# A change to a kernel

A Trainium2 kernel in raw Bass. Each change is traced through the code before it is run; then its result is given, and at the end why.

## The inputs

The reference program's inputs, by name, type and shape:

~~~text
x: float32 [64, 64, 256]
cond_1024: float32 [64, 256]
mask_Bx1x1xS_ff0: float32 [64, 1, 1, 64]
L0_cond_c_attn_w: float32 [256, 768]
L0_cond_c_attn_b: float32 [768]
L0_cond_c_proj_w: float32 [256, 256]
L0_cond_c_proj_b: float32 [256]
L0_cond_uk_w: float32 [256, 256]
L0_cond_uk_b: float32 [256]
L0_cond_uv_w: float32 [256, 256]
L0_cond_uv_b: float32 [256]
L0_attn_Wq: float32 [256, 256]
L0_attn_bq: float32 [256]
L0_attn_Wk: float32 [256, 256]
L0_attn_bk: float32 [256]
L0_attn_Wv: float32 [256, 256]
L0_attn_bv: float32 [256]
L0_attn_gamma: float32 [256]
L0_attn_beta: float32 [256]
L0_cond2_Wx: float32 [256, 1024]
L0_cond2_Wh: float32 [256, 1024]
L0_cond2_b: float32 [1024]
L0_ffn_w_gate: float32 [704, 256]
L0_ffn_w_up: float32 [704, 256]
L0_ffn_w_down: float32 [256, 704]
~~~

## The kernel

This version passes the check below. Parts that the changes do not touch are left out, as marked.

~~~python
from contextlib import ExitStack
import concourse.bass as bass
from concourse import mybir
from concourse.alu_op_type import AluOpType as ALU
F32 = mybir.dt.float32
F16 = mybir.dt.float16
BF16 = mybir.dt.bfloat16
ACT = mybir.ActivationFunctionType
AX = mybir.AxisListType
B = 64
S = 64
D = 256
H = 16
HD = D // H
FF = 704
BLK = 16
P = 128
C = D // P
NT = B * S // P
KEYS = S + 1
# ... lines 21 to 27 left out
BIAS_C = sum(n for _, n, _ in BIASES)
W_A = 32.0
W_P = 32.0
W_L = 16.0
# ... lines 32 to 45 left out
class Tile:
    def __init__(self, loop, b):
        self.loop, self.b, self.parity = loop, b, b % 2
    def number(self):
        return self.b if self.loop is None else self.loop * 2 + self.b
    def pair(self):
        return self.b // 2 if self.loop is None else self.loop + self.b // 2
    def count(self, nth=1, per=1, back=0):
        c = per * (self.b - back) + nth
        return c if self.loop is None else self.loop * (2 * per) + c
    def pair_count(self, back=0):
        c = 16 * (self.b // 2 - back + 1)
        return c if self.loop is None else self.loop * 16 + c
def after(eng, sem, value):
    if isinstance(value, int) and value <= 0:
        return
    eng.wait_ge(sem, value)
def pipeline(eng, depth, step, first=4):
    last = NT - 2
    def at(n):
        step([Tile(None, n - k) if 0 <= n - k < NT else None for k in range(depth)])
    for n in range(first):
        at(n)
    with eng.Fori(0, (last - first) // 2) as loop:
        for odd in range(2):
            step([Tile(loop, first + odd - k) for k in range(depth)])
    for n in range(last, NT + depth - 1):
# ... lines 73 to 77 left out
class Fp4:
    STEPS = 6
    SCALED = 4
    def __init__(self, sb, name, n, room=None, small=None):
        self.n = n
        self.amax, self.inverse = small or (sb(f"{name}_amax", [P, n // BLK]), sb(f"{name}_inverse", [P, n // BLK]))
        self.scale = sb(f"{name}_scale", [P, n // BLK])
        self.value, self.magnet = room or (sb(f"{name}_value", [P, n]), sb(f"{name}_magnet", [P, n], BF16))
    def magnitude(self, act, n):
        return act.activation(self.magnet[:, 0:n], self.value[:, 0:n], ACT.Abs, scale=MAGIC)
    def round(self, dve, src, n, work, count, magnet_ready, ready_count, steps=range(1, STEPS + 1)):
# ... lines 89 to 91 left out
        run = {
            1: lambda: dve.tensor_reduce(self.amax[:, 0:nb], src, AX.X, ALU.max, apply_absolute_value=True),
            2: lambda: dve.tensor_scalar(self.scale[:, 0:nb], self.amax[:, 0:nb], 1.0 / 6.0, 1e-12, ALU.mult, ALU.max),
            3: lambda: dve.reciprocal(self.inverse[:, 0:nb], self.scale[:, 0:nb]),
            4: lambda: dve.scalar_tensor_tensor(out=blocks(self.value, n), in0=src, scalar=NUDGE,
                                                in1=spread(self.inverse, n), op0=ALU.mult, op1=ALU.mult),
            5: lambda: dve.scalar_tensor_tensor(out=v, in0=mag, scalar=1.25 * MAGIC, in1=v, op0=ALU.max, op1=ALU.subtract),
            6: lambda: dve.scalar_tensor_tensor(out=v, in0=mag, scalar=1.25 * MAGIC, in1=v, op0=ALU.max, op1=ALU.subtract),
        }
        for k in steps:
            if k > 1:
                dve.wait_ge(work, count(k - 1))
            if k == self.SCALED + 1:
                dve.wait_ge(magnet_ready, ready_count)
            run[k]().then_inc(work, 1)
def build(nc, inp, out):
    with ExitStack() as ctx:
        program(nc, ctx, inp, out)
def program(nc, ctx, inp, out):
    (x, cond, mask, attn_w, attn_b, proj_w, proj_b, uk_w, uk_b, uv_w, uv_b, wq, bq, wk, bk, wv, bv,
     gamma, beta, lstm_wx, lstm_wh, lstm_b, w_gate, w_up, w_down, x_columns) = inp
    def sb(name, shape, dt=F32):
        return ctx.enter_context(nc.sbuf_tensor(name, shape, dt))
    def sem(name):
        return ctx.enter_context(nc.semaphore(name))
    pair01 = ctx.enter_context(nc.psum_tensor("bank01", [P, 2 * 512], F32))
    bank2 = ctx.enter_context(nc.psum_tensor("bank2", [P, 512], F32))
    bank = [pair01[:, 0:512], pair01[:, 512:1024], bank2[:, :]]
    wide = ctx.enter_context(nc.psum_tensor("bank345", [P, 3 * 512], F32))
    bank += [wide[:, 512 * i:512 * i + 512] for i in range(3)]
    pair67 = ctx.enter_context(nc.psum_tensor("bank67", [P, 2 * 512], F32))
    bank += [pair67[:, 0:512], pair67[:, 512:1024]]
    o_ps = [bank[4 + e][:, 0:2 * (HD + 1) * (H // 2)].rearrange("p (h m n) -> p h m n", m=2, n=HD + 1) for e in range(2)]
    o_wide = wide[:, 512:1536].rearrange("p (e n) -> p e n", e=2)
    o_part = lambda m, n: o_wide[:, :, 0:2 * (HD + 1) * (H // 2)].rearrange("p e (h m n) -> p e h m n", m=2, n=HD + 1)[:, :, :, m, 0:n]
    o_total = o_wide[:, :, 0:2 * (HD + 1) * (H // 2)].rearrange("p e (h m n) -> p e h m n", m=2, n=HD + 1)[:, :, :, 0, HD]
    by_bank = lambda t: t.rearrange("p (e h) d -> p e h d", e=2)
    x_cols_pairs = x_columns.rearrange("(c p) (n r) -> n p c r", p=P, r=2 * P)
    x_pairs = x.rearrange("b s d -> (b s) d").rearrange("(n j p) d -> n p j d", j=2, p=P)
    mask_sides = mask.rearrange("(n e) u v s -> e n (u v s)", e=2)
    x1_dram = nc.dram_tensor("x1_rows", (B * S, D), F32, kind="Internal").ap()
    x1_tiles = x1_dram.rearrange("(n p) d -> n p d", p=P)
    x1_steps = x1_dram.rearrange("(b s) d -> s b d", s=S)
    out_steps = out.rearrange("b s d -> s b d")
    bias_dram = nc.dram_tensor("bias_rows", (3, 3 * D + 3 * D + G4), BF16, kind="Internal").ap()
    vimg_dram = nc.dram_tensor("image_values", (B, H * (HD + 1)), F32, kind="Internal").ap()
    vimg_sides = vimg_dram.rearrange("(n e) c -> e n c", e=2)
    ident = sb("ident", [P, P])
    ident16 = sb("ident16", [P, P], F16)
    head_mask = sb("head_mask", [P, P])
    head_col = sb("head_col", [P, P // HD])
    causal = sb("causal", [P, KEYS])
    ones_bf = sb("ones_bf", [96, P], BF16)
    neg_half = sb("neg_half", [P, 1])
    eps_ln = sb("eps_ln", [P, 1])
    x1T_all = sb("x1T16", [P, 2, C, B, S], F16)
    x1T16 = [x1T_all[:, i] for i in range(2)]
    x1T_room = [t.rearrange("p c b s -> p (c b s)").bitcast(F32) for t in x1T16]
    bias_cols = sb("bias_cols", [P, BIAS_C])
    bias_part = sb("bias_part", [P, 3, BIAS_C], BF16)
    bias_rows = sb("bias_rows_sb", [96, 6 * D], BF16)
    bias_bf = {"attn": bias_rows[:, 0:3 * D], "proj": bias_rows[:, 3 * D:4 * D], "kv2": bias_rows[:, 4 * D:6 * D],
               "lstm": sb("lstm_b_bf", [96, 2, 4, P], BF16)}
    attn16 = sb("attn16", [P, 2, C, 3 * D], F16)
    proj16 = sb("proj16", [P, 2, C, D], F16)
    lin16 = sb("lin16", [P, 2, C, 3 * D], F16)
    wx16 = sb("wx16", [P, 2, C, G4], F16)
    wh16 = sb("wh16", [P, 2, C, G4], F16)
    gu16 = sb("gu16", [P, 2, C, 2 * FF], F16)
    dn16 = sb("dn16", [P, 2, FFC, D], F16)
    img_wT = sb("img_wT", [P, C, 2 * D])
# ... lines 163 to 172 left out
    x_in = sb("x_in", [P, C, 2 * P])
# ... lines 174 to 177 left out
    vimg_in = sb("vimg_in", [P, 2, H, HD + 1])
    o_img = sb("o_img", [P, 2, H, HD + 1])
    add_mask = sb("add_mask", [P, NT, KEYS])
    prob = sb("prob", [P, H, KEYS])
    row_max = sb("row_max", [P, H])
    p16 = sb("p16", [P, H, 2, S], F16)
# ... lines 184 to 187 left out
    onT16 = sb("onT16", [P, 2, D], F16)
# ... lines 189 to 191 left out
    k2 = sb("k2", [P, D])
    v2 = sb("v2", [P, C, P + 2])
# ... lines 194 to 206 left out
    x_res = sb("x_res", [P, 2, D])
# ... lines 208 to 216 left out
    lstm_bias_rows = x_in.rearrange("p c r -> p (c r)")
# ... lines 218 to 225 left out
    xqT16 = sb("xqT16", [P, C, 2, P], F16)
    h_coarse = sb("h_coarse", [P, FF // BLK], BF16)
    h_fine = sb("h_fine", [P, FF // BLK])
    one_h = sb("one_h", [P, FF // BLK])
    hqT16 = sb("hqT16", [P, 2, 2, FFC, P], F16)
    ffn_room = sb("ffn_room", [P, 3 * FFC * D])
    at = 0
    ffn = []
    for n in (FF, FF, FF, FF, FFC * P, 2 * D, 2 * D):
        ffn.append(ffn_room[:, at:at + n])
        at += n
    gate_sig, silu, up_rows, hid, hq = ffn[0:5]
    hq_split = hq.bitcast(F16).rearrange("p (a n) -> p a n", a=2)
    x1_res, out_rows = [a.rearrange("p (q d) -> p q d", q=2) for a in ffn[5:7]]
    fp4_w = {k: Fp4(sb, f"w_{k}", FFC * D, (ffn_room[:, FFC * D * i:FFC * D * (i + 1)],
                                            hqT16[:, 0].rearrange("p a k n -> p (a k n)").bitcast(BF16)))
             for i, k in enumerate(FP4_JOBS)}
    names = """ident_zero v16_zero consts_pool consts_dve w_ps w_hi w_done bias_work bias_stored split_hi scaled_w ffn_ps ffn_hi ffn_done
        cond_ps img_ps img_work kimg_ps vimg_ready vimg_stored setup_done quant_w
        xT_hi xT_lo qk_ps qkv_ps qk_hi qk_again qk_split v_hi v_lo kimg_in
        mask_ready scores_ps masked max_ready shifted probs p_hi p_lo img_part pv_ps sp_passed pe_passed dve_passed
        o_copied o_seeded o_sums o_added o_norm onT_ps onT_hi onT_lo y_ps y_sb yT_ps yT_hi yT_lo q2_ps q2_sb kv2_ps k2_sb v2_sb
        kv_ps kv_masked ctx_ps den_ready den_inv ctx_div resid stats_ready mean_ready var_ready
        rstd_ready neg_ready offset_ready z_ready zg_ready xb_ready x1_ready x1_hi x1_lo x1T_in
        bias_in gates_ps sig_if sig_o tanh_g i_g cell_ready tanh_c h_ready h_hi h_lo
        hT_ps magnet_w magnet_x magnet_h up_sb quant_x xq_ready xq_hi xq_lo b_passed b_zero gate_ps up_ps gate_sig_ready gate_done hid_ready
        quant_h h_parts hq_hi hq_lo down_ps out_ready""".split()
    s = {name: sem(name) for name in names}
    x_loaded = sem("x_loaded")
    mask_loaded = sem("mask_loaded")
    vimg_loaded = sem("vimg_loaded")
    xres_loaded = sem("xres_loaded")
    hqT_in = [sem(f"hqT_in{i}") for i in range(2)]
    xqT_in = sem("xqT_in")
    x1_stored = [sem(f"x1_stored{i}") for i in range(2)]
    qkT_in = sem("qkT_in")
    pT_in = [sem(f"pT_in{e}") for e in range(2)]
    x1_loaded = [sem(f"x1_loaded{i}") for i in range(2)]
    out_stored = [sem(f"out_stored{i}") for i in range(2)]
    w_loaded = {k: sem(f"w_loaded_{k}") for k in ("img_b",) +
                ("attn", "proj", "wx", "wh", "wq", "wk", "wv", "uk", "uv", "gate", "up", "down", "small", "cond", "bias_cols", "lstm_rows",
                 "bias")}
    block = ctx.enter_context(nc.Block())
    rows = lambda w: w.rearrange("(c p) n -> p c n", p=P)
    JOBS = ["attn", "uk", "uv", "proj", "wq", "wk", "wv"]
    prob_room = prob[:, :, :].rearrange("p h k -> p (h k)")
    raw_of = {"attn": x1T_room[0][:, 0:6 * D], "proj": x1T_room[0][:, 6 * D:8 * D],
              "wq": x1T_room[0][:, 8 * D:10 * D], "wk": x1T_room[0][:, 10 * D:12 * D],
              "wv": x1T_room[0][:, 12 * D:14 * D], "wx": x1T_room[1][:, 0:2 * G4], "wh": x1T_room[1][:, 2 * G4:4 * G4],
              "uk": prob_room[:, 0:2 * D], "uv": prob_room[:, 2 * D:4 * D]}
    for k in FP4_JOBS:
        raw_of[k] = fp4_w[k].value
    def raw(k, c, n):
        return raw_of[k][:, 0:c * n].rearrange("p (c n) -> p c n", c=c)
    def units(k):
        if k in ("attn", "proj"):
            t, f, n = {"attn": (attn16, W_A, 3 * D), "proj": (proj16, W_P, D)}[k]
            return [([], raw(k, C, n), t[:, 0], t[:, 1], f)]
        found = []
        if k in ("wq", "wk", "wv", "uk", "uv"):
            src = raw(k, C, D)
            ps = lambda bk: bk.rearrange("p (c n) -> p c n", c=C)
            tr = lambda bk: [(ps(bk)[:, c, P * o:P * o + P], src[:, o, P * c:P * c + P]) for c in range(C) for o in range(C)]
            if k in ("uk", "uv"):
                at = D * ("uk", "uv").index(k)
                found.append((tr, ps, img_wT[:, :, at:at + D], None, 1.0))
            else:
                at = D * ("wq", "wk", "wv").index(k)
                found.append((tr, ps, lin16[:, 0, :, at:at + D], lin16[:, 1, :, at:at + D], W_L))
# ... lines 295 to 328 left out
    def unit_source(eng, k, u, i_ps):
        if i_ps is None:
# ... lines 331 to 334 left out
    def ffn_units(t4, place):
        return FFN_AT.get((t4.b, place), []) if t4 and t4.loop is None else []
    FFN_AT = {(NT - 2, "outer"): range(0, 2), (NT - 2, "heads"): range(2, 4), (NT - 1, "outer"): range(4, 6),
              (NT - 1, "ctx"): range(6, 8), (NT - 1, "mean"): range(8, 10), (NT - 1, "end"): range(10, 12)}
    SCALE_AT = {1: "down", 3: "gate", 5: "up"}
    parts3 = ((0, 0), (0, 1), (1, 0))
    def mask_count(t):
        c = 32 * (t.b // 2 + 1)
        return c if t.loop is None else t.loop * 32 + c
    def hold(eng, sem, value, passed):
        if isinstance(value, int) and value <= 0:
            return
        eng.wait_ge(sem, value)
        eng.sem_inc(s[passed], 1)
    def halves(t, e):
        return t[:, 8 * e:8 * e + 8].rearrange("p (r s) n -> p s r n", s=2)
    def out_count(t):
        c = 32 * (t.b // 2)
        return c if t.loop is None else t.loop * 32 + c
    def x_of(t):
        return x_in[:, :, P * t.parity:P * t.parity + P]
    def x_part(t, part):
        return xT16[:, t.parity, part, :].rearrange("p (c r) -> p c r", c=C)
# ... lines 358 to 360 left out
    def _(sp):
# ... lines 362 to 370 left out
        for (name, n, _), b in zip(BIASES, (attn_b, proj_b, bk, bv, lstm_b)):
# ... lines 372 to 375 left out
        sp.dma_start(img_b[:, 0:D], uk_b.partition_broadcast(B)).then_inc(w_loaded["img_b"], 16)
        sp.dma_start(img_b[:, D:2 * D], uv_b.partition_broadcast(B)).then_inc(w_loaded["img_b"], 16)
        sp.wait_ge(s["bias_work"], 8)
        at = 0
        for name, n, row in BIASES:
            sp.dma_start(bias_dram[:, row:row + P * n].rearrange("i (p c) -> p i c", c=n),
                         bias_part[:, :, at:at + n], allow_slow_non_contiguous=True).then_inc(s["bias_stored"], 16)
            at += n
        sp.dma_start(x_in[:, :, :], x_cols_pairs[0]).then_inc(x_loaded, 16)
        sp.dma_start(gamma_sb[:, :], gamma.partition_broadcast(P)).then_inc(small, 16)
        sp.dma_start(beta_sb[:, :], beta.partition_broadcast(P)).then_inc(small, 16)
        sp.dma_start(bq_sb[:, :], bq.rearrange("(c p) -> p c", p=P),
                     allow_slow_non_contiguous=True).then_inc(small, 16)
        sp.wait_ge(s["bias_stored"], 16 * len(BIASES))
        for i in range(3):
            sp.dma_start(bias_rows[32 * i:32 * i + 1, :], bias_dram[i:i + 1, 0:6 * D]).then_inc(w_loaded["bias"], 16)
            sp.dma_start(bias_bf["lstm"][32 * i:32 * i + 1, :, :, :],
                         bias_dram[i:i + 1, 6 * D:].rearrange("o (j h u) -> o h j u", j=4, h=2)).then_inc(w_loaded["bias"], 16)
        for b in range(2):
            sp.dma_start(add_mask[64 * b:64 * b + 64, :, 0:S], mask_sides[b].partition_broadcast(S)).then_inc(mask_loaded, 16)
        def late_loads():
            sp.dma_start(raw("down", C, FF), rows(w_down)).then_inc(w_loaded["down"], 16)
            sp.dma_start(raw("wx", C, G4), rows(lstm_wx)).then_inc(w_loaded["wx"], 16)
            sp.dma_start(raw("wh", C, G4), rows(lstm_wh)).then_inc(w_loaded["wh"], 16)
            sp.wait_ge(s["consts_dve"], 1)
            for k, w in (("gate", w_gate), ("up", w_up)):
                sp.dma_start(raw(k, FFC, D)[:, 0:FFC - 1, :],
                             w[0:P * (FFC - 1), :].rearrange("(c p) n -> p c n", p=P)).then_inc(w_loaded[k], 16)
                sp.dma_start(raw(k, FFC, D)[0:FFR, FFC - 1, :], w[P * (FFC - 1):FF, :]).then_inc(w_loaded[k], 16)
        def probs_turn(t, e):
            hold(sp, s["p_lo"], t.count(e + 1, 2), "sp_passed")
# ... lines 407 to 427 stand in the diff
                hold(sp, s["scores_ps"], t1.count(2, 2, back=1), "sp_passed")
                for b in range(2):
                    r = slice(64 * b, 64 * b + 64)
                    sp.dma_start_transpose(qkT[:, b, :, 0:S], qk16[r].rearrange("p h s d -> p (h s d)")).then_inc(qkT_in, 16)
                if t1.loop is None and t1.b == 0:
# ... lines 433 to 448 stand in the diff
            sp.dma_start(lstm_bias_rows[B * h:B * h + B, :].rearrange("p (j u) -> p j u", j=4),
                         lstm_b.rearrange("(j h u) -> h j u", j=4, h=2)[h].partition_broadcast(B)).then_inc(w_loaded["lstm_rows"], 16)
        for q in range(2):
            sp.wait_ge(x1_stored[q], 16 * NT // 2)
        def step(tiles):
            _, t2, _, t4, t5 = tiles
            if t4:
                q = t4.parity
                after(sp, s["out_ready"], t4.count(back=2))
                if t4.loop is None and t4.b == 0:
                    sp.wait_ge(s["ffn_done"], len(ffn_plan))
                    sp.wait_ge(s["b_zero"], 1)
                for e in range(2):
                    sp.dma_start(x1_res[64 * e:64 * e + 64, q, :], x1_steps[t4.number() * 2 + e]).then_inc(x1_loaded[q], 16)
            if t2:
                hold(sp, s["xq_lo"], t2.count(), "b_passed")
                hold(sp, s["up_ps"], t2.count(back=1), "b_passed")
                for c in range(C):
                    sp.dma_start_transpose(xqT16[:, c, :, :].rearrange("p a (e b) -> p (a e) b", e=2),
                                           xq_split[64 * c:64 * c + 64, :, :].rearrange("p a n -> p (a n)")).then_inc(xqT_in, 16)
            if t4:
                for a, ready in enumerate(("hq_hi", "hq_lo")):
                    hold(sp, s[ready], t4.count(), "b_passed")
                    hold(sp, s["down_ps"], t4.count(back=2), "b_passed")
                    sp.dma_start_transpose(hqT16[:, q, a], hq_split[:, a]).then_inc(hqT_in[a], 16)
            if t5:
                q = t5.parity
                sp.wait_ge(s["out_ready"], t5.count())
                for e in range(2):
                    sp.dma_start(out_steps[t5.number() * 2 + e], out_rows[64 * e:64 * e + 64, q, :]).then_inc(out_stored[q], 16)
        pipeline(sp, 5, step, first=6)
        for q in range(2):
            sp.wait_ge(out_stored[q], 16 * NT)
    @block.gpsimd
    def _(pool):
# ... lines 484 to 499 left out
        c = causal[0:S, 0:S]
        pool.affine_select(out=c, in_=c, compare_op=ALU.is_ge, fill=MASK_OUT * SCORE, base=0,
                           pattern=[[-1, S]], channel_multiplier=1).then_inc(s["ident_zero"], 1)
# ... lines 503 to 511 left out
            pool.tensor_tensor(prob[:, r, :], prob[:, r, :], row_max[:, r, None].to_broadcast([P, 8, KEYS]),
                               ALU.subtract).then_inc(s["shifted"], 1)
        def probs_lo(t, e):
            r = slice(8 * e, 8 * e + 8)
            pool.wait_ge(s["p_hi"], t.count(e + 1, 2))
            pool.tensor_tensor(p16[:, r, 1, :], prob[:, r, 0:S], p16[:, r, 0, :], ALU.subtract).then_inc(s["p_lo"], 1)
        def image_part(t, e):
            pool.wait_ge(s["probs"], t.count(e + 1, 2))
            if e == 0:
                pool.wait_ge(vimg_loaded, t.count(per=32, nth=32))
                after(pool, s["o_seeded"], t.count(back=2))
            weight = prob[:, 8 * e:8 * e + 8, S:KEYS].rearrange("p (s r) k -> p s r k", s=2)
            pool.tensor_tensor(halves(o_img[:, t.parity], e), halves(vimg_in[:, t.parity], e), weight.to_broadcast([P, 2, 4, HD + 1]),
                               ALU.mult).then_inc(s["img_part"], 1)
        def step(tiles):
            t1, t2, _, t4, t5 = tiles
            if t2:
                shift(t2, 0)
            if t1:
                after(pool, s["scores_ps"], t1.count(2, 2, back=1))
                pool.tensor_copy(qkT[:, :, H // 2:H, S:KEYS].rearrange("p b g o -> p g (b o)"),
                                 kimgT[:, :, bass.ds(t1.number() * 2, 2)]).then_inc(s["kimg_in"], 1)
            if t5:
                pool.wait_ge(s["mean_ready"], t5.count())
                after(pool, s["rstd_ready"], t5.count(back=1))
                after(pool, s["z_ready"], t5.count(back=1))
                pool.tensor_tensor(var_eps[:, :], mean_var[:, 1:2], eps_ln[:, :], ALU.add).then_inc(s["var_ready"], 1)
                pool.wait_ge(s["var_ready"], t5.count())
                pool.tensor_tensor(rstd[:, :], var_eps[:, :], neg_half[:, :], ALU.pow).then_inc(s["rstd_ready"], 1)
# ... lines 541 to 553 stand in the diff
                after(pool, x1_stored[t5.parity], t5.pair_count(back=1))
# ... lines 555 to 561 stand in the diff
                    k = SCALE_AT[t4.b]
                    f, n = FP4_JOBS.index(k), N_FP4[k]
                    pool.wait_ge(s["quant_w"], Fp4.STEPS * (f + 1))
                    pool.tensor_tensor(blocks(fp4_w[k].value, n), blocks(fp4_w[k].value, n), spread(fp4_w[k].scale, n),
                                       ALU.mult).then_inc(s["scaled_w"], 1)
                pool.wait_ge(s["ctx_div"], t4.count())
                pool.wait_ge(s["y_sb"], t4.count())
                after(pool, s["z_ready"], t4.count(back=1))
                pool.tensor_tensor(res_rows[:, :], ctx_rows[:, :], y_rows[:, t4.parity, :], ALU.add).then_inc(s["resid"], 1)
        pipeline(pool, 5, step, first=10)
        def step(tiles):
            t1, t2, _, t4 = tiles
            if t2:
                pool.wait_ge(s["quant_x"], t2.count(Fp4.STEPS, Fp4.STEPS))
                after(pool, s["xq_lo"], t2.count(back=1))
                pool.tensor_tensor(blocks(xq, D), blocks(fp4_x.value, D), spread(fp4_x.scale, D),
                                   ALU.mult).then_inc(s["xq_ready"], 1)
            if t4:
                pool.wait_ge(s["quant_h"], t4.count(2, Fp4.STEPS))
                after(pool, s["hq_hi"], t4.count(back=1))
                after(pool, s["hq_lo"], t4.count(back=1))
                pool.tensor_tensor(h_coarse[:, :], fp4_h.scale[:, :], one_h[:, :], ALU.mult).then_inc(s["h_parts"], 1)
                pool.wait_ge(s["h_parts"], t4.count(1, 2))
                pool.tensor_tensor(h_fine[:, :], fp4_h.scale[:, :], h_coarse[:, :], ALU.subtract).then_inc(s["h_parts"], 1)
                pool.wait_ge(s["quant_h"], t4.count(Fp4.STEPS, Fp4.STEPS))
                if t2:
                    pool.wait_ge(s["xq_lo"], t2.count())
                after(pool, hqT_in[0], t4.count(per=16, nth=16, back=1))
                pool.tensor_tensor(blocks(hq_split[:, 0], FF), blocks(fp4_h.value, FF), spread(h_coarse, FF),
                                   ALU.mult).then_inc(s["hq_hi"], 1)
                pool.wait_ge(s["h_parts"], t4.count(2, 2))
                after(pool, hqT_in[1], t4.count(per=16, nth=16, back=1))
# ... lines 594 to 599 left out
    def _(pe):
# ... lines 601 to 605 left out
        ps_units = [p for p in plan if p[3] is not None]
# ... lines 607 to 634 left out
        def bias(dst, name, lo, hi):
            pe.matmul(dst, ones_bf[:, :], bias_bf[name][:, lo:hi], start=True, stop=False, skip_group_check=True)
        def qk(t):
            pe.wait_ge(s["xT_lo"], t.count())
            if t.loop is None and t.b == 0:
# ... lines 640 to 645 left out
            product(bank[2], lambda a, c: xT16[:, t.parity, a, P * c:P * c + P], lambda b, c: attn16[:, b, c, 0:2 * D], False)\
                .then_inc(s["qk_ps"], 1)
        def v_twice(t, h):
# ... lines 649 to 652 left out
            for c in range(C):
                for a, b in parts3:
                    for copy in range(2):
                        last = pe.matmul(bank[3][64 * copy:64 * copy + 64, D * h:D * h + D],
                                         xT16[:, t.parity, a, P * c + 64 * h:P * c + 64 * h + 64], attn16[:, b, c, 2 * D:3 * D],
# ... lines 658 to 660 left out
        def scores(t, e):
            if e == 0:
                hold(pe, qkT_in, t.count(per=32, nth=32), "pe_passed")
                hold(pe, s["kimg_in"], t.count(), "pe_passed")
            hold(pe, s["masked"], t.count(e, 2), "pe_passed")
            for g in range(4):
                for b in range(2):
                    for side in range(2):
                        r, q = slice(64 * side, 64 * side + 64), slice(64 * b, 64 * b + 64)
                        last = pe.matmul(bank[side][q, KEYS * g:KEYS * g + KEYS], qkT[r, b, 4 * e + g, 0:S],
                                         qkT[r, b, H // 2 + 4 * e + g, 0:KEYS], start=True, stop=True, skip_group_check=True)
            last.then_inc(s["scores_ps"], 1)
        def attend(t, e):
            pe.wait_ge(pT_in[e], t.count(per=16, nth=16))
# ... lines 675 to 677 left out
            for side in range(2):
                for r in range(4):
                    for b in range(2):
                        q = slice(64 * b, 64 * b + 64)
                        last = pe.matmul(o_ps[e][q, 2 * r + side, :, :], pT[:, 8 * e + 4 * side + r, q],
                                         v16[:, t.parity, b, :, 8 * e + 2 * r + side, 0:HD + 1], start=True, stop=True,
# ... lines 684 to 690 left out
        def project(t):
            pe.wait_ge(s["onT_lo"], t.count())
            bias(bank[6][:, 0:D], "proj", 0, D)
            product(bank[6][:, 0:D], lambda a, c: onT16[:, a, P * c:P * c + P], lambda b, c: proj16[:, b, c, :],
                    False).then_inc(s["y_ps"], 1)
# ... lines 696 to 702 left out
        def linear_kv(t):
            bias(bank[6], "kv2", 0, 2 * D)
            product(bank[6], lambda a, c: yT16[:, a, P * c:P * c + P], lambda b, c: lin16[:, b, c, D:3 * D],
                    False).then_inc(s["kv2_ps"], 1)
        def outer(t):
            for q in ("k2_sb", "v2_sb", "q2_sb"):
                pe.wait_ge(s[q], t.count())
            for m in range(C):
                for b in range(2):
                    r = slice(64 * b, 64 * b + 64)
                    last = pe.matmul(bank[7 - b][:, (P + 2) * m:(P + 2) * (m + 1)], k2[r, P * m:P * m + P], v2[r, m, :],
                                     start=True, stop=True, skip_group_check=True)
            last.then_inc(s["kv_ps"], 1)
# ... lines 716 to 724 left out
        def ffn_transpose(t4, place):
            for i in ffn_units(t4, place):
                if i == 0:
                    pe.wait_ge(s["scaled_w"], len(FP4_JOBS))
                    pe.wait_ge(s["o_norm"], NT)
# ... lines 730 to 745 left out
        def lstm_products(t, e, chunks=range(C)):
            at = t.number() * 2 + e
# ... lines 748 to 762 left out
        def step(tiles):
            t1, t2, t3, t4, t5 = tiles
# ... lines 765 to 779 left out
            if t3:
                if t2:
                    pe.wait_ge(s["masked"], t2.count(2, 2))
                rows_transpose(t3, bank[0], o_rows[:, :, :].rearrange("p h d -> p (h d)"), "o_norm", "onT_ps")
# ... lines 784 to 795 left out
            if t3:
                rows_transpose(t3, bank[6][:, D:2 * D], y_rows[:, t3.parity, :], "y_sb", "yT_ps")
# ... lines 798 to 807 left out
        def gate_up(t, part):
            if part == 0:
                pe.wait_ge(xqT_in, t.count(per=32, nth=32))
# ... lines 811 to 818 left out
        def h_transpose(t, e):
            pe.wait_ge(s["h_ready"], t.count(e + 1, 2))
            pe.transpose(bank[6][:, P * e:P * e + P], h_rows[:, t.parity, e, :], ident[:, :]).then_inc(s["hT_ps"], 1)
        def down(t):
            dst = bank[7][:, 0:D]
            after(pe, s["out_ready"], t.count(back=1))
            for part, pairs in ((0, ((0, 0), (0, 1))), (1, ((1, 0),))):
                pe.wait_ge(hqT_in[part], t.count(per=16, nth=16))
                for k in range(FFC):
                    for a, m in pairs:
                        last = pe.matmul(dst, hqT16[:, t.parity, a, k, :], dn16[:, m, k, :], start=k == 0 and (a, m) == (0, 0),
                                         stop=k == FFC - 1 and a == 1, skip_group_check=True)
            last.then_inc(s["down_ps"], 1)
        pe.wait_ge(s["x1T_in"], 16 * NT)
        pe.wait_ge(s["ffn_done"], len(ffn_plan))
        lstm_products(Tile(None, 0), 0).then_inc(s["gates_ps"], 1)
        def step(tiles):
            t1, _, t3, _, t5 = tiles
# ... lines 837 to 851 left out
            if t1 and t1.b < NT - 1:
# ... lines 853 to 856 left out
            if t1 and t1.b < NT - 1:
                lstm_products(Tile(None, t1.b + 1), 0, [1])
        for n in range(NT + 4):
            step([Tile(None, n - k) if 0 <= n - k < NT else None for k in range(5)])
    @block.scalar
    def _(act):
        for k, u, i, i_ps in plan:
            src = unit_source(act, k, u, i_ps)
            if u[3] is None:
                continue
            act.activation(u[2], src, ACT.Copy, scale=u[4]).then_inc(s["w_hi"], 1)
        def split_hi(k, dst):
            loaded(act, k)
            act.activation(dst[:, 0], raw(k, C, G4), ACT.Copy).then_inc(s["split_hi"], 1)
# ... lines 871 to 875 left out
        def chore(t, place):
            if t and t.loop is None and (t.b, place) in chores:
                chores[t.b, place]()
        def x_hi(t):
            act.wait_ge(x_loaded, t.pair_count())
            after(act, s["qkv_ps"], t.count(back=2))
            act.copy(x_part(t, 0), x_of(t)).then_inc(s["xT_hi"], 1)
        def hi(t, dst, src, ready, done, free=None):
            act.wait_ge(s[ready], t.count())
            if free:
                after(act, s[free], t.count(back=1))
            act.copy(dst, src).then_inc(s[done], 1)
        def exp(t, e):
            act.wait_ge(s["shifted"], t.count(e + 1, 2))
            r = slice(8 * e, 8 * e + 8)
            act.activation(prob[:, r, :], prob[:, r, :], ACT.Exp, scale=1.0 / SCORE).then_inc(s["probs"], 1)
        def probs_hi(t, e):
            r = slice(8 * e, 8 * e + 8)
            act.wait_ge(s["probs"], t.count(e + 1, 2))
            after(act, pT_in[e], t.count(per=16, nth=16, back=1))
            act.copy(p16[:, r, 0, :], prob[:, r, 0:S]).then_inc(s["p_hi"], 1)
        def ffn_hi(t4, *places):
            for i in [i for place in places for i in ffn_units(t4, place)]:
                act.wait_ge(s["ffn_ps"], i + 1)
                _, ps, dst, _, factor = ffn_plan[i]
                act.activation(dst, ps(bank[FFN_BANKS[i % len(FFN_BANKS)]]), ACT.Copy, scale=factor).then_inc(s["ffn_hi"], 1)
        def step(tiles):
            t1, t2, t3, t4, t5 = tiles
            if t1 and (t1.loop is not None or t1.b < NT - 1):
                x_hi(Tile(t1.loop, t1.b + 1))
            if t1:
                act.wait_ge(s["qk_ps"], t1.count())
                after(act, qkT_in, t1.count(per=32, nth=32, back=1))
                act.copy(qk16[:, :, 0, :], bank[2].rearrange("p (h d) -> p h d", d=HD)).then_inc(s["qk_hi"], 1)
                act.wait_ge(s["qk_hi"], t1.count())
                act.copy(qk16[:, 0:H, 1, :], qk16[:, 0:H, 0, :])
                act.copy(qk16[:, H:, 2, :], qk16[:, H:, 0, :]).then_inc(s["qk_again"], 1)
            chore(t1, 0)
            if t4:
                act.wait_ge(s["q2_ps"], t4.count())
                after(act, s["ctx_ps"], t4.count(back=1))
                for m in range(C):
                    last = act.activation(q2T[:, m, :], bank[7][:, D + P * m:D + P * m + P], ACT.Relu,
                                          bias=bq_sb[:, m:m + 1], scale=1.0 / W_L)
                last.then_inc(s["q2_sb"], 1)
            if t2:
                exp(t2, 0)
            if t3:
# ... lines 924 to 954 stand in the diff
                act.copy(v16[:, t1.parity, :, 0, :, 0:HD], bank[3].rearrange("p (b h d) -> p b h d", b=2, d=HD))\
                    .then_inc(s["v_hi"], 1)
            ffn_hi(t4, "heads", "ctx")
            chore(t1, 1)
            if t3:
                act.wait_ge(s["y_ps"], t3.count())
# ... lines 961 to 966 stand in the diff
                after(act, s["x1T_in"], t5.count(per=16, nth=16, back=1))
                act.copy(x1_split[:, 0, :], x1_rows[:, t5.parity, :]).then_inc(s["x1_hi"], 1)
            ffn_hi(t4, "mean")
            if t5:
                if not t4:
                    ffn_hi(t5, "end")
        x_hi(Tile(None, 0))
        pipeline(act, 5, step, first=10)
        act.activation(warm[:, :], eps_ln[:, :], ACT.Sigmoid)
        def lstm_gates(t, e):
            g = bank[e]
            act.wait_ge(s["gates_ps"], t.count(e + 1, 2))
            after(act, s["h_ready"], t.count(e, 2))
            act.activation(sig[:, 0:4 * B], g[:, 0:4 * B], ACT.Sigmoid).then_inc(s["sig_if"], 1)
            act.activation(tan_g[:, :], g[:, 6 * B:8 * B], ACT.Tanh).then_inc(s["tanh_g"], 1)
            act.activation(sig[:, 4 * B:6 * B], g[:, 4 * B:6 * B], ACT.Sigmoid).then_inc(s["sig_o"], 1)
        def lstm_tanh(t, e):
            act.wait_ge(s["cell_ready"], t.count(e + 1, 2))
            act.activation(tan_c[e], cell[:, :], ACT.Tanh).then_inc(s["tanh_c"], 1)
        def lstm_hi(t, e):
            act.wait_ge(s["hT_ps"], t.count(e + 1, 2))
            act.copy(h16[:, 0, :, :].rearrange("p c b -> p (c b)"), bank[6][:, P * e:P * e + P]).then_inc(s["h_hi"], 1)
        def lstm_bias(t, e):
            if t.loop is None and t.b == NT - 1:
                return
            if t.loop is None and t.b == 0 and e == 0:
                act.wait_ge(w_loaded["lstm_rows"], 16 * 2)
            act.wait_ge(s["h_ready"], t.count(e + 1, 2))
            act.copy(bank[e], lstm_bias_rows).then_inc(s["bias_in"], 1)
        def step(tiles):
            t1, t2, t3, t4 = tiles
# ... lines 998 to 1008 left out
            if t3:
                act.wait_ge(s["gate_ps"], t3.count())
                after(act, s["gate_done"], t3.count(back=1))
                act.activation(gate_sig[:, :], wide[:, 0:FF], ACT.Sigmoid, scale=1.0 / W_G).then_inc(s["gate_sig_ready"], 1)
            if t2:
                act.wait_ge(s["xq_ready"], t2.count())
                after(act, xqT_in, t2.count(per=32, nth=32, back=1))
# ... lines 1016 to 1025 left out
    def _(dve):
# ... lines 1027 to 1032 left out
        dve.memset(v2[:, :, P:P + 2], 1.0)
        dve.memset(cell[:, :], 0.0)
        dve.memset(one_h[:, :], 1.0)
        dve.memset(add_mask[:, :, S:KEYS], 0.0)
# ... lines 1037 to 1067 left out
        for (name, n, _), factor in zip(BIASES, (W_A, W_P, W_L, W_L, 1.0)):
# ... lines 1069 to 1079 left out
        for k, u, i, i_ps in plan:
            src = unit_source(dve, k, u, i_ps)
            if u[3] is None:
# ... lines 1083 to 1096 left out
        dve.tensor_copy(causal[S:P, :], causal[0:S, :]).then_inc(s["v16_zero"], 1)
# ... lines 1098 to 1117 left out
        def chore(t, half):
            if t and t.loop is None:
# ... lines 1120 to 1124 left out
        def x_lo(t):
            after(dve, s["qkv_ps"], t.count(back=2))
            lo(t, x_part(t, 1), x_of(t), x_part(t, 0), "xT_hi", "xT_lo")
        def masked(t, e):
            if e == 0 and t.loop is None and t.b == 0:
# ... lines 1130 to 1132 left out
            after(dve, s["img_part"], t.count(e + 1, 2, back=1))
            for side in range(2):
                at = 8 * e + 4 * side
                last = dve.tensor_tensor(prob[:, at:at + 4, :],
                                         bank[side][:, 0:4 * KEYS].rearrange("p (r k) -> p r k", k=KEYS),
                                         add_mask[:, bass.ds(t.number(), 1), :].to_broadcast([P, 4, KEYS]), ALU.add)
# ... lines 1139 to 1144 left out
        def passed(sem, value):
            hold(dve, sem, value, "dve_passed")
        def ffn_lo(t4, place):
            for i in ffn_units(t4, place):
                dve.wait_ge(s["ffn_hi"], i + 1)
                _, ps, high, dst, factor = ffn_plan[i]
                lo_part(dve, dst, ps(bank[FFN_BANKS[i % len(FFN_BANKS)]]), factor, high).then_inc(s["ffn_done"], 1)
        def step(tiles):
            t1, t2, t3, t4, t5, t6 = tiles
            ctx_ps = bank[7][:, 0:C * (P + P // HD)].rearrange("p (m n) -> p m n", m=C)
            if t1 and (t1.loop is not None or t1.b < NT - 1):
                x_lo(Tile(t1.loop, t1.b + 1))
# ... lines 1157 to 1174 left out
            if t6:
                dve.wait_ge(s["x1_hi"], t6.count())
                dve.tensor_tensor(x1_split[:, 1, :], x1_rows[:, t6.parity, :], x1_split[:, 0, :], ALU.subtract)\
                    .then_inc(s["x1_lo"], 1)
            if t3:
                dve.wait_ge(s["o_copied"], t3.count())
                dve.wait_ge(s["img_part"], t3.count(2, 2))
                dve.tensor_tensor(o_part(0, HD + 1), o_part(0, HD + 1), by_bank(o_img[:, t3.parity]), ALU.add)\
# ... lines 1183 to 1188 left out
                after(dve, s["onT_ps"], t3.count(back=1))
                dve.tensor_tensor(by_bank(o_rows[:, :, :]), o_part(0, HD),
                                  by_bank(o_rec[:, :, None].to_broadcast([P, H, HD])), ALU.mult).then_inc(s["o_norm"], 1)
            if t4:
                dve.wait_ge(s["kv_ps"], t4.count())
# ... lines 1194 to 1199 left out
            if t3:
                lo(t3, onT16[:, 1, :], bank[0][:, 0:D], onT16[:, 0, :], "onT_hi", "onT_lo")
# ... lines 1202 to 1217 left out
            if t1:
                dve.wait_ge(s["v_hi"], t1.count())
                dve.tensor_tensor(v16[:, t1.parity, :, 1, :, 0:HD], bank[3].rearrange("p (b h d) -> p b h d", b=2, d=HD),
                                  v16[:, t1.parity, :, 0, :, 0:HD], ALU.subtract).then_inc(s["v_lo"], 1)
            if t1:
                if t1.loop is None and t1.b == 0:
                    dve.wait_ge(mask_loaded, 16 * 2)
                    dve.scalar_tensor_tensor(out=add_mask[:, :, 0:S], in0=add_mask[:, :, 0:S], scalar=SCORE,
                                             in1=causal[:, None, 0:S].to_broadcast([P, NT, S]), op0=ALU.mult, op1=ALU.add)\
# ... lines 1227 to 1250 left out
        def lstm_h(t, e):
# ... lines 1252 to 1254 left out
            dve.tensor_tensor(h_rows[:, t.parity, e, :], sig[:, 4 * B:6 * B], tan_c[e], ALU.mult).then_inc(s["h_ready"], 1)
# ... lines 1256 to 1262 left out
        def quant_x(t, steps):
            fp4_x.round(dve, h_rows[:, t.parity, :, :].rearrange("p e u -> p (e u)"), D, s["quant_x"], lambda k: t.count(k, K), s["magnet_x"], t.count(), steps)
        def store_rows(t):
            q = t.parity
# ... lines 1267 to 1271 left out
        def step(tiles):
            t1, t2, t3, t4, t5 = tiles
# ... lines 1274 to 1319 left out
def kernel(**inputs):
# ... lines 1321 to 1325 left out
    inputs["x_columns"] = np.asarray(inputs["x"]).reshape(B * S, D).T
# ... lines 1327 to 1330 left out
    out = nc.dram_tensor("out", (B, S, D), F32, kind="ExternalOutput").ap()
    build(nc, args, out)
    return run_bass_kernel_spmd(nc, [arrays], core_ids=[0]).results[0]["out"]
~~~

## The check

Each version is built for the chip and then run in the instruction-level simulator with its race detector on. The run must end, and the outputs must be finite and agree with the reference within bounds. A version can fail by a data race, a semaphore race, a deadlock, NaN or inf, wrong values, a read of memory that it has not written, or a refusal by the build. The simulator fills memory that was never written with NaN and refuses most reads of bytes that still belong to an earlier tile.

## Change 1, to the kernel above

~~~diff
--- before.py
+++ after.py
@@ -407,21 +407,8 @@
             hold(sp, s["pv_ps"], t.count(e + 1, 2, back=1), "sp_passed")
             r = slice(8 * e, 8 * e + 8)
             sp.dma_start_transpose(pT[:, r, :], p16[:, r].rearrange("p h i k -> p (h i k)")).then_inc(pT_in[e], 16)
-        def image_values(t):
-            hold(sp, s["img_part"], t.count(2, 2, back=2), "sp_passed")
-            for b in range(2):
-                sp.dma_start(vimg_in[64 * b:64 * b + 64, t.parity].rearrange("p h c -> p (h c)"),
-                             vimg_sides[b][t.number()].partition_broadcast(S)).then_inc(vimg_loaded, 16)
         def step(tiles):
-            t1, t2, _, t4, _, t6 = tiles
-            if t1 and (t1.loop is not None or t1.b > 0):
-                image_values(t1)
-            if t4 and t4.parity == 0:
-                after(sp, s["xb_ready"], t4.count(back=1))
-                sp.dma_start(x_res[:, :, :], x_pairs[t4.pair()]).then_inc(xres_loaded, 16)
-            if t1 and t1.parity == 0 and (t1.loop is not None or t1.b < NT - 2):
-                sp.wait_ge(s["xT_lo"], t1.count(2))
-                sp.dma_start(x_in[:, :, :], x_cols_pairs[t1.pair() + 1]).then_inc(x_loaded, 16)
+            t1, t2, _, _, _, t6 = tiles
             if t1:
                 hold(sp, s["qk_again"], t1.count(), "sp_passed")
                 hold(sp, s["qk_split"], t1.count(), "sp_passed")
@@ -433,16 +420,17 @@
                     sp.wait_ge(s["vimg_ready"], 1)
                     sp.dma_start(vimg_dram, vimg_rows[:, :, :].rearrange("b h c -> b (h c)")).then_inc(s["vimg_stored"], 16)
                     sp.wait_ge(s["vimg_stored"], 16)
-                    image_values(t1)
                     late_loads()
+            if t2:
+                probs_turn(t2, 0)
             if t6:
                 hold(sp, s["x1_lo"], t6.count(), "sp_passed")
                 sp.dma_start_transpose(x1T_all[:, :, :, bass.ds(t6.number() * 2, 2), :].rearrange("p i c b s -> p (i c) (b s)"),
                                        x1_split[:, :, :].rearrange("p i d -> p (i d)")).then_inc(s["x1T_in"], 16)
+            if t2:
+                probs_turn(t2, 1)
+            if t6:
                 sp.dma_start(x1_tiles[t6.number()], x1_rows[:, t6.parity, :]).then_inc(x1_stored[t6.parity], 16)
-            if t2:
-                probs_turn(t2, 0)
-                probs_turn(t2, 1)
         pipeline(sp, 6, step, first=10)
         sp.wait_ge(s["xT_lo"], NT)
         for h in range(2):
@@ -541,13 +529,13 @@
             if t2:
                 image_part(t2, 0)
                 shift(t2, 1)
+            if t2:
+                probs_lo(t2, 0)
+                image_part(t2, 1)
+                probs_lo(t2, 1)
             if t5:
                 pool.wait_ge(s["z_ready"], t5.count())
                 pool.tensor_tensor(zg_rows[:, :], z_rows[:, :], gamma_sb[:, :], ALU.mult).then_inc(s["zg_ready"], 1)
-            if t2:
-                probs_lo(t2, 0)
-                image_part(t2, 1)
-                probs_lo(t2, 1)
             if t5:
                 pool.wait_ge(s["zg_ready"], t5.count())
                 pool.wait_ge(s["xb_ready"], t5.count())
@@ -555,7 +543,7 @@
                 after(pool, s["x1_lo"], t5.count(back=2))
                 pool.tensor_tensor(x1_rows[:, t5.parity, :], zg_rows[:, :], xb_rows[:, :], ALU.add).then_inc(s["x1_ready"], 1)
             if t4:
-                pool.wait_ge(xres_loaded, t4.pair_count())
+                pool.wait_ge(xres_loaded, t4.count(per=16, nth=16))
                 after(pool, s["x1_ready"], t4.count(back=1))
                 pool.tensor_tensor(xb_rows[:, :], x_res[:, t4.parity, :], beta_sb[:, :], ALU.add).then_inc(s["xb_ready"], 1)
                 if t4.loop is None and t4.b in SCALE_AT:
@@ -924,31 +912,31 @@
                 after(act, s["o_added"], t3.count(back=1))
                 act.wait_ge(s["pv_ps"], t3.count(2, 2))
                 act.copy(by_bank(o_sum[:, :, :]), o_part(1, HD)).then_inc(s["o_copied"], 1)
-            if t4:
-                act.wait_ge(s["kv2_ps"], t4.count())
-                after(act, s["kv_ps"], t4.count(back=1))
-                act.activation(k2[:, :], bank[6][:, 0:D], ACT.Relu, scale=1.0 / W_L).then_inc(s["k2_sb"], 1)
-                act.activation(v2[:, :, 0:P], bank[6][:, D:2 * D].rearrange("p (c n) -> p c n", c=C), ACT.Copy,
-                               scale=1.0 / W_L).then_inc(s["v2_sb"], 1)
+            if t2:
+                probs_hi(t2, 0)
             if t5:
                 act.wait_ge(s["mean_ready"], t5.count())
                 act.activation(neg_mean[:, :], mean_var[:, 0:1], ACT.Copy, scale=-1.0).then_inc(s["neg_ready"], 1)
                 act.wait_ge(s["neg_ready"], t5.count())
                 act.wait_ge(s["rstd_ready"], t5.count())
                 act.activation(offset[:, :], neg_mean[:, :], ACT.Copy, scale=rstd[:, 0:1]).then_inc(s["offset_ready"], 1)
+            if t4:
+                act.wait_ge(s["kv2_ps"], t4.count())
+                after(act, s["kv_ps"], t4.count(back=1))
+                act.activation(k2[:, :], bank[6][:, 0:D], ACT.Relu, scale=1.0 / W_L).then_inc(s["k2_sb"], 1)
+                act.activation(v2[:, :, 0:P], bank[6][:, D:2 * D].rearrange("p (c n) -> p c n", c=C), ACT.Copy,
+                               scale=1.0 / W_L).then_inc(s["v2_sb"], 1)
+            if t2:
+                exp(t2, 1)
+                probs_hi(t2, 1)
+            if t3:
+                hi(t3, onT16[:, 0, :], bank[0][:, 0:D], "onT_ps", "onT_hi", "y_ps")
+            if t5:
                 act.wait_ge(s["offset_ready"], t5.count())
                 after(act, s["zg_ready"], t5.count(back=1))
                 act.activation(z_rows[:, :], res_rows[:, :], ACT.Identity, bias=offset[:, 0:1], scale=rstd[:, 0:1])\
                     .then_inc(s["z_ready"], 1)
-            if t2:
-                probs_hi(t2, 0)
-            if t3:
-                hi(t3, onT16[:, 0, :], bank[0][:, 0:D], "onT_ps", "onT_hi", "y_ps")
-            if t2:
-                exp(t2, 1)
             ffn_hi(t4, "outer")
-            if t2:
-                probs_hi(t2, 1)
             if t1:
                 act.wait_ge(s["qkv_ps"], t1.count())
                 after(act, s["pv_ps"], t1.count(2, 2, back=2))
@@ -961,6 +949,23 @@
                 after(act, s["resid"], t3.count(back=2))
                 after(act, s["yT_ps"], t3.count(back=1))
                 act.activation(y_rows[:, t3.parity, :], bank[6][:, 0:D], ACT.Copy, scale=1.0 / W_P).then_inc(s["y_sb"], 1)
+            if t1 and t1.parity == 0 and (t1.loop is not None or t1.b < NT - 2):
+                act.wait_ge(s["xT_lo"], t1.count(2))
+                act.dma_start(x_in[:, :, :], x_cols_pairs[t1.pair() + 1]).then_inc(x_loaded, 16)
+            if t3 and t3.parity == 0:
+                after(act, s["xb_ready"], t3.count(back=2))
+                act.dma_start(x_res[:, t3.parity:t3.parity + 1, :], x_pairs[t3.pair()][:, 0:1]).then_inc(xres_loaded, 16)
+            if t3 and t3.parity == 1:
+                after(act, s["xb_ready"], t3.count(back=2))
+                act.dma_start(x_res[:, t3.parity:t3.parity + 1, :], x_pairs[t3.pair()][:, 1:2]).then_inc(xres_loaded, 16)
+            if t1:
+                if t1.loop is None and t1.b == 0:
+                    act.wait_ge(s["vimg_stored"], 16)
+                after(act, s["img_part"], t1.count(2, 2, back=2))
+                for b in range(2):
+                    act.dma_start(vimg_in[64 * b:64 * b + 64, t1.parity].rearrange("p h c -> p (h c)"),
+                                  vimg_sides[b][t1.number()].partition_broadcast(S)).then_inc(vimg_loaded, 16)
+            if t3:
                 hi(t3, yT16[:, 0, :], bank[6][:, D:2 * D], "yT_ps", "yT_hi", "kv2_ps")
             if t5:
                 act.wait_ge(s["x1_ready"], t5.count())
~~~

### Trace

1. The diff, in order.
 - SP: `image_values` (`vimg_in`, `vimg_loaded`), the `x_res` load (`xres_loaded`) and the `x_in` refill (`x_loaded`) leave the queue. `probs_turn(t2, 0)` goes before the `x1T_all` transpose, `probs_turn(t2, 1)` before the `x1_tiles` store.
 - Pool: `probs_lo` and `image_part(t2, 1)` go ahead of the `zg_rows` product.
 - Pool: the `xres_loaded` target becomes `t4.count(per=16, nth=16)`.
 - ACT: `probs_hi(t2, 0)`, the offset block, `k2`/`v2`, `exp(t2, 1)`, `probs_hi(t2, 1)`, `onT16` and `z_rows` are reordered.
 - ACT: the `x_in`, one-tile `x_res` and `vimg_in` DMAs are added before the `yT16` copy.

2. Does the `x_in` refill overwrite live data? For tile b=0, ACT runs `x_hi(1)` at the top of the step, then waits `xT_lo >= t1.count(2)` = 2. DVE's `lo` for tile 1 waits `xT_hi`, so xT_lo=2 covers both readers of both halves. The refill takes pair 1. In step 1, `x_hi(2)` waits `x_loaded >= 32`: 16 from SP's first load and 16 from this one. In the loop, b=10, loop=0 waits 12 and loads pair 6. The last refill is at tile 28 for NT=32, loading pair 15; tile 30 is excluded by `t1.b < NT - 2`. SP's later `xT_lo >= NT` still guards the `lstm_bias_rows` alias. Each increment follows a met earlier wait, so the move is sound.

3. `x_res`, first trips. Tile 0 loads slot 0 from `x_pairs[0][:, 0:1]`, tile 1 loads slot 1; `after(..., t3.count(back=2))` is -1 and 0, both skipped. Tile 2 waits `xb_ready >= 1`, so tile 0's read of slot 0 is over. Middle: tile 11 waits 10, covering tiles 0..9, and takes slot 1. Last: tile 31 waits 30. Pool's target for tile n is 16(n+1), one DMA per tile. Source and destination are both [128, 1, 256] F32, legal for an HWDGE copy. Bytes and counts agree.

4. Can one load satisfy another's wait on `xres_loaded`? ACT's `xb_ready` wait shows only that tile n-2 was consumed, so by that wait alone loads n-1 and n can be in flight together while Pool waits for 16n. The Trainium skill's DMA page warns that completion is not FIFO per issuing engine and that two in-flight DMAs on one semaphore can fill each other's count. On the chip this is a real exposure. What the check counts can be tested on `vimg_loaded`. The earlier SP code issued tile n after `img_part >= 2(n-1)`, which proves only tiles through n-2 consumed, while Pool waits 32n for tile n-1. That is the same guard distance on one queue, and that version passes the detector. The new pair also comes from one queue, in order, with 128-partition transfers that post 16 each. The suspicion stays as a residual risk, not a demonstrated failure.

5. `vimg_in` on ACT. Tile 0 waits `vimg_stored >= 16`, so the DRAM image is written. Tile 2 waits `img_part >= 2`, tile 0's two halves, before reusing slot 0. Tile 12 waits 22, tiles 0..10. Pool's image_part for n waits 32(n+1), two DMAs each. All loads share the ACT queue, none remains on SP. Operands are the former ones, and `t1.number()` uses ACT's own loop value.

6. Does the ACT wait on `vimg_stored` block its own producer? SP reaches the store after `qk_again` and `qk_split` of tile 0 and `vimg_ready`. ACT has issued tile 0's `qk_again`, `v_hi` and its one chore before the wait. `late_loads()` follows the store and needs nothing from the image load. If `vimg_ready` needed DVE step 1, `x_lo(2)` would need ACT step 1 and a cycle would form. The producer of `vimg_ready` lies in left-out lines, so no printed line shows such a dependence.

7. ACT order against Pool, steady step with t2 and t5. Pool: shift 0, variance and rstd, `image_part(t2, 0)`, shift 1, `probs_lo(t2, 0)`. ACT: `exp(t2, 0)`, `probs_hi(t2, 0)`, then the `rstd_ready` wait. Shift 0 precedes rstd on Pool, so exp 0 runs; rstd needs no ACT result that ACT issues after its `rstd_ready` wait. Then `kv2_ps`, then `exp(t2, 1)` on shift 1, whose Pool predecessors are already fed. `probs_lo(t2, 0)` needs p_hi 0, issued earlier. `image_part(t2, 1)` and `probs_lo(t2, 1)` need exp 1 and p_hi 1, both ahead of `z_ready`. Pool asks for z only afterwards, and ACT supplies it after the onT copy. No cycle among these.

8. Does `onT_hi` after `exp(t2, 1)` close a loop through DVE? PE's `rows_transpose` of t3 waits `masked >= t2.count(2, 2)` and `o_norm`. DVE's `lo(t3, onT16...)` needs `onT_hi`, which needs that transpose, so both maskings of t2 must precede it on DVE. The row maximum feeding shift 1 sits in left-out lines; nothing printed puts it after onT_lo. `o_norm` needs `o_copied`, issued on ACT before all of this, and img_part of t3 from the step before.

9. SP. `probs_turn(t2, 0)` needs p_lo 0, which needs p_hi 0 and no SP action of this step beyond previous `pT_in`. The x1T transpose needs `x1_lo` of t6, whose x1_hi comes from the previous ACT step. `probs_turn(t2, 1)` needs p_lo 1, now earlier on Pool. ACT's x1_hi of t5 waits `x1T_in` for t6, issued between the two turns. The `x1_rows` store for t6 comes before Pool reuses that slot at the next tile of equal parity, held by `x1_stored[t5.parity]`. All transposes remain on SP, so the skill's corruption of two transposing streams is not opened by the plain ACT copies.

10. The reordered vectors. `offset` and `neg_mean` keep their `neg_ready` and `offset_ready` waits. `rstd` is rewritten only after `z_ready` back=1. `res_rows` is rewritten by Pool for t4 only after `z_ready >= t4.count(back=1)`, the z of t5, so the later z still reads old rows. `xb_rows` is rewritten after `x1_ready` of t5. `k2`/`v2` keep their `kv_ps` guard, and `p16` keeps `pT_in[e]` back=1.

11. Weighing. No printed line yields a certain fault. The possible ones are a startup cycle through `vimg_ready` and the shared count of `xres_loaded`. The riskiest new access is the one-tile `x_res` load; `after(act, s["xb_ready"], t3.count(back=2))` closes the overwrite, and the semaphore overlap resembles one the check already accepts. The forecast is a pass.

Verdict before the run: it passes the check (chance of passing: 75 in 100).

### Result

The version failed with a semaphore race.

~~~text
SemaphoreRace: Activation (I-7980) increments semaphore 219:xres_loaded from 496 to 512 and is not ordered after Pool (I-1274)'s wait for it >= 496, which can be met by Activation (I-7938) (incremented it to 496) and also by this update: on hardware the wait may pass after either.
~~~

## Trying a fix

Step 4 found this exposure. Activation's I-7980 is tile 31's `x_res` load; Pool's I-1274 waits for tile 30's 496, which I-7938 supplies. `xb_ready >= 30` vouches only for tile 29. Each load needs its predecessor's full count first; waiting on `xres_loaded` itself adds no Pool dependence.

~~~diff
--- before.py
+++ after.py
@@ -955,7 +955,9 @@
             if t3 and t3.parity == 0:
                 after(act, s["xb_ready"], t3.count(back=2))
+                after(act, xres_loaded, t3.count(per=16, nth=0))
                 act.dma_start(x_res[:, t3.parity:t3.parity + 1, :], x_pairs[t3.pair()][:, 0:1]).then_inc(xres_loaded, 16)
             if t3 and t3.parity == 1:
                 after(act, s["xb_ready"], t3.count(back=2))
+                after(act, xres_loaded, t3.count(per=16, nth=0))
                 act.dma_start(x_res[:, t3.parity:t3.parity + 1, :], x_pairs[t3.pair()][:, 1:2]).then_inc(xres_loaded, 16)
             if t1:
~~~

Tile n now waits for 16n: skipped at 0, 16 at tile 1, 496 at tile 31. The increment to 512 then follows all those that Pool's wait counted, which is sufficient. Each awaited load was issued a step earlier on ACT, so no cycle arises. `vimg_loaded` is already ordered: `exp(t2, 1)` follows Pool's image wait through `shifted`. A fault hidden later in the run, or in left-out lines, remains the main risk. Chance of passing: 88 in 100.

The patched version passed the check.

The pass confirms the added waits: load n is issued only after the increments up to 16n, so the patch cures the fault (the patched version was not run on a chip). It gives up the overlap of two `x_res` loads, and ACT's later work in the step waits too. No run tested either added wait alone, and the message names only an odd-tile load; an even-tile load's `xb_ready` wait, too, vouches only for the tile two back. The sentence "Each load needs its predecessor's full count first" is too strict: an order after Pool's previous wait, or a semaphore per slot, would also do. No other printed place needs the same mend.

## Why change 1 failed

The message reports the missing order, and the Trainium skill's DMA page gives the reason: a load's 16 increments come from engines that finish independently, so two loads on one semaphore can fill each other's count. Before the change, one load brought two tiles after `t4.count(back=1)` on `xb_ready`, with every earlier Pool wait over. On a chip, Pool could read part of an `x_res` slot before it lands (not run).

The trace in hindsight. Step 4 found the exposure and then let it go: "The suspicion stays as a residual risk, not a demonstrated failure." It assumed that the old `vimg_loaded` pattern showed what the detector accepts, and that one queue with "128-partition transfers that post 16 each" softened the overlap. The skill warning it cited rejects the second; an analogy with a passing version cannot settle the first. Step 3's numbers were right, but they covered only reuse of a slot. The guard loosened from `back=1` to `back=2` on a single semaphore was the visible sign. Step 11 carried the error into the forecast with "the semaphore overlap resembles one the check already accepts".

Step 5 did not test the moved `vimg_loaded` for sharing. It closes: Pool's wait in `image_part(t2, 0)` precedes `shift(t2, 1)`, and ACT's `exp(t2, 1)` waits for that before loading t1. Step 11's possible startup cycle through `vimg_ready` did not occur in the patched version, which keeps those lines.

To carry over. When a load is split so that two slots are in flight, check whether each new increment is ordered after the waiter's previous wait on that same semaphore, or after the increments which that wait counted: for a `>=` wait either order is sufficient. A guard that frees only the slot two tiles back gives neither: add a wait for the previous load's full count or a semaphore per slot, unless another wait gives the order, as for `vimg_loaded` here.
